# Graph message passing followed by a top-2 mixture-of-experts feed-forward layer

A Trainium2 kernel in raw Bass, and a series of changes to it. Each change is traced through the code, then its result is given.

The kernel handles 16 batches in groups of 6, 6 and 4. For each batch the vector engine normalises `xs`, the tensor engine transposes and projects it into `ps_a`, the scalar engine and the vector engine split the result into fp16 high and low halves in `haug`, and `messages` multiplies it by the cast adjacency `a16` into `ps_b`, which `aggregate` scales and adds back to `xs`. A router then picks two experts per token, ranks the tokens by matrix products, and the GPSIMD queue scatters their fp16 rows into per-expert tiles in DRAM. The expert layers run tile by tile with two-deep buffers chosen by `par`, and the results are gathered and mixed into `xs`. Every engine has its own instruction stream, and named semaphores whose thresholds are functions of the batch number `b` or the tile number `k` order them.

## The inputs

The reference program's inputs, by name, type and shape:

~~~text
x: float32 [16, 512, 128]
adj: int32 [16, 512, 512]
L0_gnn_W_msg: float32 [128, 128]
L0_gnn_W_upd: float32 [128, 128]
L0_gnn_bias: float32 [128]
L0_ffn_Wr: float32 [128, 8]
L0_ffn_br: float32 [8]
L0_ffn_ln_g: float32 [8, 128]
L0_ffn_ln_b: float32 [8, 128]
L0_ffn_W1: float32 [8, 128, 512]
L0_ffn_b1: float32 [8, 512]
L0_ffn_W2: float32 [8, 512, 128]
L0_ffn_b2: float32 [8, 128]
~~~

## The kernel

This version passes the check below.

~~~python
from contextlib import ExitStack
import concourse.bass as bass
from concourse import mybir
ALU = mybir.AluOpType
ACT = mybir.ActivationFunctionType
AX_X = mybir.AxisListType.X
F32 = mybir.dt.float32
F16 = mybir.dt.float16
I32 = mybir.dt.int32
U32 = mybir.dt.uint32
P = 128
GROUPS = (6, 6, 4)
TILE = 256
EPS = 1e-5
BIG = 3e38
RSQRT_SEED = 1597463007.0
def kernel_body(nc, x, adj, W_msg, W_upd, bias, Wr, br, ln_g, ln_b, W1, b1, W2, b2, out):
    B, S, D = x.shape
    E, _, H = W1.shape
    TB = S // P
    HB = H // P
    Q = TILE // P
    assert D == P and sum(GROUPS) == B and all(n % 2 == 0 and n > 2 for n in GROUPS)
    G = len(GROUPS)
    B0 = [sum(GROUPS[:g]) for g in range(G)]
    NTOK = [n * TB for n in GROUPS]
    NTILE = [2 * n * S // TILE + E - 1 for n in GROUPS]
    K0 = [sum(NTILE[:g]) for g in range(G)]
    NMAX = max(NTOK)
    SHIFT = TILE.bit_length() - 1
    ctx = ExitStack()
    with ctx:
        def sb(name, shape, dt):
            return ctx.enter_context(nc.sbuf_tensor(name, shape, dt))
        def psum(name, shape):
            return ctx.enter_context(nc.psum_tensor(name, shape, F32))
        def sem(name):
            return ctx.enter_context(nc.semaphore(name))
        rows_d = [nc.dram_tensor(f"rows_{g}", (NTILE[g] * TILE, 2 * D), F16, kind="Internal").ap() for g in range(G)]
        outs_d = [nc.dram_tensor(f"outs_{g}", (NTILE[g] * TILE, D), F32, kind="Internal").ap() for g in range(G)]
        ident = sb("ident", [P, P], F32)
        ident16 = sb("ident16", [P, P], F16)
        before = sb("before", [P, P], F16)
        ones16 = sb("ones16", [P, P], F16)
        ones = sb("ones", [P, NMAX * E], F32)
        desc = sb("desc", [P, E], F32)
        tile_no = sb("tile_no", [P, max(NTILE)], F32)
        wgnn = sb("wgnn", [P, 2 * D], F32)
        bias_bc = sb("bias_bc", [P, D], F32)
        wr = sb("wr", [P, E], F32)
        br_bc = sb("br_bc", [P, E], F32)
        b2_bc = sb("b2_bc", [P, E * D], F32)
        vecs = sb("vecs", [2 * E + E * HB, D], F32)
        vecsT = sb("vecsT", [P, 2 * E + E * HB], F32)
        b1p = sb("b1p", [P, E * HB], F32)
        w1s = sb("w1s", [P, 2, E * H], F16)
        w2s = sb("w2s", [P, 2, E * H], F16)
        stage1 = sb("stage1", [P, 2, H], F32)
        stage2 = sb("stage2", [P, 2, H], F32)
        zero = sb("zero", [P, 2048], F16)
        xs = sb("xs", [P, B * TB, D], F32)
        shared = sb("shared", [P, 2 * 2 * NMAX * D], F32)
        used = [0]
        def carve(words):
            used[0] += words
            assert used[0] <= 2 * 2 * NMAX * D
            return shared[:, used[0] - words:used[0]]
        adj_raw = carve(2 * TB * S).bitcast(I32).rearrange("p (a t j) -> p a t j", a=2, t=TB)
        a16 = carve(TB * S).bitcast(F16).rearrange("p (a t j) -> p a t j", a=2, t=TB)
        xn = carve(2 * TB * D).rearrange("p (a t f) -> p a t f", a=2, t=TB)
        xnT = carve(2 * TB * P).rearrange("p (a n) -> p a n", a=2)
        haug = carve(TB * (2 * D + 2)).bitcast(F16).rearrange("p (a t f) -> p a t f", a=2, t=TB)
        upd = carve(2 * TB * D).rearrange("p (a t f) -> p a t f", a=2, t=TB)
        gsum = carve(TB * D).rearrange("p (t f) -> p t f", t=TB)
        yg = shared[:].rearrange("p (a c t f) -> p a c t f", a=2, c=2, f=D)
        dmax = sb("dmax", [P, TB], F32)
        drec = sb("drec", [P, TB], F32)
        rdeg = sb("rdeg", [P, TB], F32)
        st = sb("st", [P, NMAX, 6], F32)
        mean = sb("mean", [P, NMAX], F32)
        var = sb("var", [P, NMAX], F32)
        rstd = sb("rstd", [P, NMAX], F32)
        rstd2 = sb("rstd2", [P, NMAX], F32)
        sA = sb("sA", [P, NMAX], F32)
        sB = sb("sB", [P, NMAX], F32)
        sI = sb("sI", [P, NMAX], I32)
        xh = sb("xh", [P, 2, NMAX, 2 * D], F16)
        lg = sb("lg", [P, NMAX, E], F32)
        cand = sb("cand", [P, NMAX, E], F32)
        pick1 = sb("pick1", [P, NMAX, E], F32)
        pick2 = sb("pick2", [P, NMAX, E], F32)
        top1 = sb("top1", [P, NMAX], F32)
        top2 = sb("top2", [P, NMAX], F32)
        key = sb("key", [P, NMAX], F32)
        mask = sb("mask", [P, E, NMAX], F16)
        run = sb("run", [P, E * NMAX], F32)
        pos = sb("pos", [P, E, NMAX], F32)
        cnt = sb("cnt", [P, E], F32)
        tiles_i = sb("tiles_i", [P, E], I32)
        tiles = sb("tiles", [P, E], F32)
        tend = sb("tend", [P, E], F32)
        off = sb("off", [P, E], F32)
        cmpt = sb("cmpt", [1, max(NTILE), E], F32)
        tile_exp = sb("tile_exp", [1, sum(NTILE)], I32)
        slot = sb("slot", [P, 2, B * TB], U32)
        ediff = sb("ediff", [P, NMAX], F32)
        eexp = sb("eexp", [P, NMAX], F32)
        eden = sb("eden", [P, NMAX], F32)
        wt = sb("wt", [P, 2, B * TB], F32)
        xrow = sb("xrow", [P, 2, Q * 2 * D], F16)
        xsT = sb("xsT", [P, 2, 2 * TILE], F16)
        act = sb("act", [P, 2, HB, TILE], F32)
        ht = sb("ht", [P, 2, 2, HB, TILE], F16)
        yrow = sb("yrow", [P, 2, Q, D], F32)
        ps_a = psum("ps_a", [P, HB, TILE])
        ps_b = psum("ps_b", [P, HB, TILE])
        ps_h = [ps_a, ps_b]
        ps_t = psum("ps_t", [P, 512])
        ps_y = [psum(f"ps_y{i}", [P, 512]) for i in range(2)]
        ps_w = psum("ps_w", [P, 512])
        ps_lg = ps_y[0]
        ps_t16 = ps_t[:, 0:TILE].bitcast(F16)
        const_dma = sem("const_dma")
        vecs_dma = sem("vecs_dma")
        x_loaded = [sem(f"x_loaded{g}") for g in range(G)]
        adj_loaded = [sem(f"adj_loaded{i}") for i in range(2)]
        w1_loaded = [sem(f"w1_loaded{i}") for i in range(2)]
        w2_loaded = [sem(f"w2_loaded{i}") for i in range(2)]
        zeroed = sem("zeroed")
        consts_made = sem("consts_made")
        zero_made = sem("zero_made")
        chain = sem("chain")
        adj_cast = sem("adj_cast")
        ln_ready = sem("ln_ready")
        turned = sem("turned")
        turn_copied = sem("turn_copied")
        hu_done = sem("hu_done")
        h_hi_ready = sem("h_hi_ready")
        h_ready = sem("h_ready")
        msg_done = sem("msg_done")
        deg_step = sem("deg_step")
        msg_scaled = sem("msg_scaled")
        x1_ready = sem("x1_ready")
        logits_done = sem("logits_done")
        row_hi_ready = sem("row_hi_ready")
        row_lo_ready = sem("row_lo_ready")
        mask_ready = sem("mask_ready")
        ranks_done = sem("ranks_done")
        diff_ready = sem("diff_ready")
        exp_ready = sem("exp_ready")
        routed = sem("routed")
        scattered = [sem(f"scattered{g}") for g in range(G)]
        vecs_turned = sem("vecs_turned")
        vecs_ready = sem("vecs_ready")
        w1_hi = sem("w1_hi")
        w2_hi = sem("w2_hi")
        w1_lo = sem("w1_lo")
        w2_lo = sem("w2_lo")
        b1_done = sem("b1_done")
        weights_ready = sem("weights_ready")
        rows_loaded = [sem(f"rows_loaded{i}") for i in range(2)]
        rows_turned = sem("rows_turned")
        rows_ready = sem("rows_ready")
        hid_done = sem("hid_done")
        act_ready = sem("act_ready")
        act_hi_ready = sem("act_hi_ready")
        act_lo_ready = sem("act_lo_ready")
        y_done = sem("y_done")
        y_copied = sem("y_copied")
        y_stored = [sem(f"y_stored{i}") for i in range(2)]
        gathered = [sem(f"gathered{g}") for g in range(G)]
        half_mixed = sem("half_mixed")
        mixed = sem("mixed")
        out_stored = sem("out_stored")
        PE, DVE, ACTE = mybir.EngineType.PE, mybir.EngineType.DVE, mybir.EngineType.Activation
        def batches(eng, g, step):
            b0, n = B0[g], GROUPS[g]
            step(b0, 0)
            with eng.Fori(0, (n - 2) // 2) as u:
                for p in range(2):
                    step(b0 + 1 + p + 2 * u, (1 + p) % 2)
            step(b0 + n - 1, 1)
        def ffn_tiles(eng, g, head, step):
            k0, n = K0[g], NTILE[g]
            for j in range(head):
                step(k0 + j, (k0 + j) % 2, (k0 + j) // 2)
            pairs = (n - head) // 2
            with eng.Fori(0, pairs) as u:
                for p in range(2):
                    c = k0 + head + p
                    step(c + 2 * u, c % 2, c // 2 + u)
            for j in range(head + 2 * pairs, n):
                step(k0 + j, (k0 + j) % 2, (k0 + j) // 2)
        def ffn_tiles_last_alone(eng, g, step):
            k0, n = K0[g], NTILE[g]
            head = 4 if g == 0 else 2
            head += (n - 1 - head) % 2
            for j in range(head):
                step(k0 + j, (k0 + j) % 2, (k0 + j) // 2)
            with eng.Fori(0, (n - 1 - head) // 2) as u:
                for p in range(2):
                    c = k0 + head + p
                    step(c + 2 * u, c % 2, c // 2 + u)
            step(k0 + n - 1, (k0 + n - 1) % 2, (k0 + n - 1) // 2)
        def expert_of(k, engine):
            return nc.values_load(tile_exp[0:1, bass.ds(k, 1)], engines=[engine], min_val=0, max_val=E - 1,
                                  skip_runtime_bounds_check_because="a sum of E - 1 comparisons")
        x_v = x.rearrange("b (p t) f -> p b t f", t=TB)
        out_v = out.rearrange("b (p t) f -> p b t f", t=TB)
        adj_v = adj.rearrange("b (p t) j -> p b (t j)", t=TB)
        rows_v = [r.rearrange("(j p q) c -> p j (q c)", p=P, q=Q) for r in rows_d]
        outs_v = [o.rearrange("(j p q) c -> p j (q c)", p=P, q=Q) for o in outs_d]
        block = ctx.enter_context(nc.Block())
        @block.sync
        def _(sp):
            sp.dma_start(xs[:, 0:NTOK[0], :].rearrange("p (b t) f -> p b t f", t=TB),
                         x_v[:, 0:GROUPS[0]]).then_inc(x_loaded[0], 16)
            sp.dma_start(adj_raw[:, 0].rearrange("p t j -> p (t j)"), adj_v[:, 0, :]).then_inc(adj_loaded[0], 16)
            for dst, src in ((wgnn[:, 0:D], W_msg), (wgnn[:, D:2 * D], W_upd), (wr[:], Wr),
                             (bias_bc[:], bias.rearrange("(a n) -> a n", a=1).to_broadcast((P, D))),
                             (br_bc[:], br.rearrange("(a n) -> a n", a=1).to_broadcast((P, E))),
                             (b2_bc[:], b2.rearrange("(a e) n -> a (e n)", a=1).to_broadcast((P, E * D)))):
                sp.dma_start(dst, src).then_inc(const_dma, 16)
            sp.dma_start(adj_raw[:, 1].rearrange("p t j -> p (t j)"), adj_v[:, 1, :]).then_inc(adj_loaded[1], 16)
            for dst, src in ((vecs[0:E, :], ln_g), (vecs[E:2 * E, :], ln_b),
                             (vecs[2 * E:, :], b1.rearrange("e (c p) -> (e c) p", p=P))):
                sp.dma_start(dst, src).then_inc(vecs_dma, 16)
            def load_adj(b, par):
                sp.wait_ge(adj_cast, b - 1)
                sp.dma_start(adj_raw[:, par:par + 1].rearrange("p a t j -> p a (t j)"),
                             adj_v[:, bass.ds(b, 1), :]).then_inc(adj_loaded[par], 16)
            def clear_rows(g):
                n = NTILE[g] * TILE * 2 * D
                cols = n // P
                flat = rows_d[g].rearrange("(p r) c -> p (r c)", p=P)
                at = 0
                while at < cols:
                    w = min(2048, cols - at)
                    sp.dma_start(flat[:, at:at + w], zero[:, 0:w]).then_inc(zeroed, 16)
                    at += w
            with sp.Fori(0, (GROUPS[0] - 2) // 2) as u:
                for p in range(2):
                    load_adj(2 + p + 2 * u, p)
            sp.wait_ge(zero_made, 1)
            clear_rows(0)
            for g in range(1, G):
                sp.dma_start(xs[:, TB * B0[g]:TB * B0[g] + NTOK[g], :].rearrange("p (b t) f -> p b t f", t=TB),
                             x_v[:, B0[g]:B0[g] + GROUPS[g]]).then_inc(x_loaded[g], 16)
            for p in range(2):
                load_adj(B0[1] + p, p)
            for e in range(E):
                if e >= 2:
                    sp.wait_ge(w1_lo, e - 1)
                    sp.wait_ge(w2_lo, e - 1)
                    sp.wait_ge(b1_done, e - 1)
                sp.dma_start(stage1[:, e % 2, :], W1[e]).then_inc(w1_loaded[e % 2], 16)
                sp.dma_start(stage2[:, e % 2, :].rearrange("p (c d) -> p c d", d=D),
                             W2[e].rearrange("(c p) d -> p c d", p=P)).then_inc(w2_loaded[e % 2], 16)
            for g in range(1, G):
                clear_rows(g)
            with sp.Fori(0, (B - B0[1] - 2) // 2) as u:
                for p in range(2):
                    load_adj(B0[1] + 2 + p + 2 * u, p)
            def load_rows(g, k, par):
                sp.dma_start(xrow[:, par:par + 1, :], rows_v[g][:, bass.ds(k - K0[g], 1), :])\
                    .then_inc(rows_loaded[par], 16)
            def store_y(g, k, par):
                sp.wait_ge(y_copied, k + 1)
                sp.dma_start(outs_v[g][:, bass.ds(k - K0[g], 1), :],
                             yrow[:, par:par + 1].rearrange("p a q d -> p a (q d)")).then_inc(y_stored[par], 16)
            def store_out(g):
                for b in range(B0[g], B0[g] + GROUPS[g]):
                    sp.wait_ge(mixed, b + 1)
                    sp.dma_start(out_v[:, b], xs[:, b * TB:(b + 1) * TB, :]).then_inc(out_stored, 16)
            LAG = 4
            for g in range(G):
                sp.wait_ge(scattered[g], 16 * 2 * NTOK[g])
                def step(k, par, half):
                    if not (isinstance(k, int) and k < 2):
                        sp.wait_ge(rows_turned, k - 1)
                    load_rows(g, k, par)
                    if not (isinstance(k, int) and k - K0[g] < LAG):
                        store_y(g, k - LAG, par)
                ffn_tiles(sp, g, LAG + 1, step)
                for k in range(K0[g] + NTILE[g] - LAG, K0[g] + NTILE[g]):
                    store_y(g, k, k % 2)
                if g >= 2:
                    store_out(g - 2)
            for g in range(G - 2, G):
                store_out(g)
            sp.wait_ge(out_stored, 16 * B)
        @block.gpsimd
        def _(pool):
            pool.memset(ident[:], 0.0).then_inc(consts_made, 1)
            pool.memset(ident16[:], 0.0).then_inc(consts_made, 1)
            pool.memset(before[:], 1.0).then_inc(consts_made, 1)
            pool.iota(desc[:], pattern=[[-1, E]], base=E, channel_multiplier=0,
                      allow_small_or_imprecise_dtypes=True).then_inc(consts_made, 1)
            pool.iota(tile_no[:], pattern=[[1, max(NTILE)]], base=0, channel_multiplier=0,
                      allow_small_or_imprecise_dtypes=True).then_inc(consts_made, 1)
            pool.wait_ge(consts_made, 5)
            for m in (ident, ident16):
                pool.affine_select(out=m[:], in_=m[:], compare_op=ALU.not_equal, fill=1.0, base=0,
                                   pattern=[[-1, P]], channel_multiplier=1).then_inc(consts_made, 1)
            pool.affine_select(out=before[:], in_=before[:], compare_op=ALU.is_gt, fill=0.0, base=0,
                               pattern=[[1, P]], channel_multiplier=-1).then_inc(consts_made, 1)
            n_clear = [-(-(NTILE[g] * TILE * 2 * D // P) // 2048) for g in range(G)]
            for g in range(G):
                pool.wait_ge(routed, g + 1)
                pool.wait_ge(row_hi_ready, B0[g] + GROUPS[g])
                pool.wait_ge(zeroed, 16 * (n_clear[0] if g == 0 else sum(n_clear)))
                for t in range(NTOK[g]):
                    for c in range(2):
                        pool.indirect_dma_start(
                            rows_d[g], bass.IndirectOffsetOnAxis(slot[:, c, TB * B0[g] + t:TB * B0[g] + t + 1], 0),
                            xh[:, g % 2, t, :], None).then_inc(scattered[g], 16)
            for g in range(G):
                for par in range(2):
                    pool.wait_ge(y_stored[par], 16 * ((K0[g] + NTILE[g] + 1 - par) // 2))
                if g >= 2:
                    pool.wait_ge(mixed, B0[g - 1])
                for t in range(NTOK[g]):
                    for c in range(2):
                        pool.indirect_dma_start(
                            yg[:, g % 2, c, t, :], None, outs_d[g],
                            bass.IndirectOffsetOnAxis(slot[:, c, TB * B0[g] + t:TB * B0[g] + t + 1], 0))\
                            .then_inc(gathered[g], 16)
        @block.scalar
        def _(a):
            def turn_copy(n, par):
                a.wait_ge(turned, n + 1)
                nc.scalar.activation(xnT[:, par, :], ps_t[:], ACT.Copy).then_inc(turn_copied, 1)
            for g in range(G):
                def cast(b, par):
                    a.wait_ge(adj_loaded[par], 8 * (b - par) + 16)
                    nc.scalar.activation(a16[:, par], adj_raw[:, par], ACT.Copy).then_inc(adj_cast, 1)
                def gnn(b, par):
                    a.wait_ge(hu_done, b + 1)
                    nc.scalar.activation(haug[:, par, :, 0:D], ps_a[:, :, 0:D], ACT.Copy).then_inc(h_hi_ready, 1)
                    if not (isinstance(b, int) and b == B0[g] + GROUPS[g] - 1):
                        turn_copy(b + B0[g] + 1, 1 - par)
                        if not (isinstance(b, int) and b == 0):
                            a.wait_ge(msg_done, b)
                        cast(b + 1, 1 - par)
                cast(B0[g], 0)
                turn_copy(2 * B0[g], 0)
                batches(a, g, gnn)
                def rows(b, par):
                    turn_copy(b + B0[g] + GROUPS[g], par)
                    j = (b - B0[g]) * TB
                    for t in range(TB):
                        i = nc.scalar.activation(xh[:, g % 2, bass.ds(j + t, 1), 0:D], xn[:, par, t:t + 1, :],
                                                 ACT.Copy, scale=rstd2[:, bass.ds(j + t, 1)])
                    i.then_inc(row_hi_ready, 1)
                if g >= 2:
                    a.wait_ge(scattered[g - 2], 16 * 2 * NTOK[g - 2])
                batches(a, g, rows)
                a.wait_ge(diff_ready, g + 1)
                nc.scalar.activation(eexp[:, 0:NTOK[g]], ediff[:, 0:NTOK[g]], ACT.Exp).then_inc(exp_ready, 1)
                if g == 0:
                    a.wait_ge(vecs_ready, 1)
                    for e in range(E):
                        a.wait_ge(w1_loaded[e % 2], 16 * (e // 2 + 1))
                        nc.scalar.activation(w1s[:, 0, e * H:(e + 1) * H], stage1[:, e % 2, :], ACT.Copy,
                                             scale=vecsT[:, e:e + 1]).then_inc(w1_hi, 1)
                        a.wait_ge(w2_loaded[e % 2], 16 * (e // 2 + 1))
                        nc.scalar.activation(w2s[:, 0, e * H:(e + 1) * H], stage2[:, e % 2, :],
                                             ACT.Copy).then_inc(w2_hi, 1)
            a.wait_ge(weights_ready, 1)
            def copy_rows(k, par):
                a.wait_ge(rows_turned, k + 1)
                nc.scalar.activation(xsT[:, par, :], ps_t16, ACT.Copy).then_inc(rows_ready, 1)
            for g in range(G):
                copy_rows(K0[g], K0[g] % 2)
                def step(k, par, half):
                    e = expert_of(k, ACTE)
                    for c in range(HB):
                        if c % 2 == 0:
                            a.wait_ge(hid_done, 2 * k + c // 2 + 1)
                        i = nc.scalar.activation(act[:, par, c, :], ps_h[par][:, c, :], ACT.Gelu,
                                                 bias=b1p[:, bass.ds(e * HB + c, 1)])
                        if c % 2 == 1:
                            i.then_inc(act_ready, 1)
                    if not (isinstance(k, int) and k == K0[g] + NTILE[g] - 1):
                        copy_rows(k + 1, 1 - par)
                ffn_tiles_last_alone(a, g, step)
        @block.tensor
        def _(pe):
            pe.wait_ge(consts_made, 8)
            pe.wait_ge(const_dma, 16 * 6)
            def turn(n, par):
                pe.wait_ge(ln_ready, n + 1)
                if not (isinstance(n, int) and n == 0):
                    pe.wait_ge(turn_copied, n)
                for t in range(TB):
                    i = pe.transpose(ps_t[:, t * P:(t + 1) * P], xn[:, par, t, :], ident[:])
                i.then_inc(turned, 1)
            for g in range(G):
                def messages(b, par):
                    pe.wait_ge(h_ready, b + 1)
                    pe.wait_ge(msg_scaled, b + 1)
                    pe.wait_ge(adj_cast, b + 1)
                    for t in range(TB):
                        for i in range(TB):
                            a_it = a16[:, par, i, :].rearrange("p (q t) -> p t q", t=TB)[:, t, :]
                            hi = (ps_b[:, t, 0:D + 1], haug[:, par, i, 0:D + 1])
                            lo = (ps_b[:, t, 0:D], haug[:, par, i, D + 2:2 * D + 2])
                            first, last = (hi, lo) if i < TB - 1 else (lo, hi)
                            pe.matmul(first[0], a_it, first[1], start=(i == 0), stop=False)
                            m = pe.matmul(last[0], a_it, last[1], start=False, stop=(i == TB - 1))
                    m.then_inc(msg_done, 1)
                def gnn(b, par):
                    pe.wait_ge(turn_copied, b + B0[g] + 1)
                    if not (isinstance(b, int) and b == B0[g]):
                        pe.wait_ge(h_ready, b)
                    for t in range(TB):
                        m = pe.matmul(ps_a[:, t, :], xnT[:, par, t * P:(t + 1) * P], wgnn[:], start=True, stop=True)
                    m.then_inc(hu_done, 1)
                    if not (isinstance(b, int) and b == B0[g] + GROUPS[g] - 1):
                        turn(b + B0[g] + 1, 1 - par)
                    if not (isinstance(b, int) and b == B0[g]):
                        messages(b - 1, 1 - par)
                turn(2 * B0[g], 0)
                batches(pe, g, gnn)
                messages(B0[g] + GROUPS[g] - 1, 1)
                def logits(b, par):
                    pe.wait_ge(turn_copied, b + B0[g] + GROUPS[g] + 1)
                    for t in range(TB):
                        m = pe.matmul(ps_lg[:, bass.ds(((b - B0[g]) * TB + t) * E, E)],
                                      xnT[:, par, t * P:(t + 1) * P], wr[:], start=True, stop=True)
                    m.then_inc(logits_done, 1)
                def router(b, par):
                    turn(b + B0[g] + GROUPS[g], par)
                    if not (isinstance(b, int) and b == B0[g]):
                        logits(b - 1, 1 - par)
                batches(pe, g, router)
                logits(B0[g] + GROUPS[g] - 1, 1)
                pe.wait_ge(mask_ready, g + 1)
                n = E * NTOK[g]
                mk = mask[:].rearrange("p e t -> p (e t)")[:, 0:n]
                pe.matmul(ps_y[1][:, 0:n], before[:], mk, start=True, stop=True)
                pe.matmul(ps_w[:, 0:n], ones16[:], mk, start=True, stop=True).then_inc(ranks_done, 1)
                if g == 0:
                    pe.wait_ge(vecs_dma, 48)
                    nv = 2 * E + E * HB
                    pe.transpose(ps_t[:, 0:nv], vecs[:], ident[0:nv, 0:nv]).then_inc(vecs_turned, 1)
                    pe.wait_ge(vecs_ready, 1)
                    pe.wait_ge(routed, 1)
                    for e in range(E):
                        pe.wait_ge(w1_loaded[e % 2], 16 * (e // 2 + 1))
                        for c in range(HB):
                            m = pe.matmul(ps_w[:, e * HB + c:e * HB + c + 1], stage1[:, e % 2, c * P:(c + 1) * P],
                                          vecsT[:, E + e:E + e + 1], start=True, stop=True)
                        m.then_inc(b1_done, 1)
                    pe.wait_ge(weights_ready, 1)
            pe.wait_ge(routed, G)
            def turn_rows(k, par, half):
                pe.wait_ge(rows_loaded[par], 16 * half + 16)
                for part in range(2):
                    for q in range(Q):
                        c = (part * Q + q) * P
                        i = pe.transpose(ps_t16[:, c:c + P], xrow[:, par, (q * 2 + part) * D:(q * 2 + part + 1) * D],
                                         ident16[:])
                i.then_inc(rows_turned, 1)
            HALVES = ((0, 0), (0, 1), (1, 0))
            def down(k, par):
                e = expert_of(k, PE)
                for q in range(Q):
                    for c in range(HB):
                        if q == 0 and c % 2 == 0:
                            pe.wait_ge(act_lo_ready, 2 * k + c // 2 + 1)
                        for w, d in HALVES:
                            m = pe.matmul(ps_y[par][:, q * D:(q + 1) * D], ht[:, par, d, c, q * P:(q + 1) * P],
                                          w2s[:, w, bass.ds(e * H + c * P, D)],
                                          start=(c == 0 and (w, d) == (0, 0)), stop=(c == HB - 1 and w == 1))
                m.then_inc(y_done, 1)
            for g in range(G):
                turn_rows(K0[g], K0[g] % 2, K0[g] // 2)
                def step(k, par, half):
                    pe.wait_ge(rows_ready, k + 1)
                    e = expert_of(k, PE)
                    for c in range(HB):
                        for w, d in HALVES:
                            m = pe.matmul(ps_h[par][:, c, :], w1s[:, w, bass.ds(e * H + c * P, P)],
                                          xsT[:, par, d * TILE:(d + 1) * TILE], start=((w, d) == (0, 0)), stop=(w == 1))
                        if c % 2 == 1:
                            m.then_inc(hid_done, 1)
                    if not (isinstance(k, int) and k == K0[g] + NTILE[g] - 1):
                        turn_rows(k + 1, 1 - par, half + par)
                    if not (isinstance(k, int) and k == K0[g]):
                        down(k - 1, 1 - par)
                ffn_tiles_last_alone(pe, g, step)
                last = K0[g] + NTILE[g] - 1
                down(last, last % 2)
        @block.vector
        def _(v):
            steps = [0]
            def link(ins):
                steps[0] += 1
                ins.then_inc(chain, 1)
                v.wait_ge(chain, steps[0])
            def statistics(n, j0):
                with v.Fori(0, n // TB) as u:
                    for t in range(TB):
                        i = v.bn_stats(st[:, bass.ds(u * TB + t, 1), :].rearrange("p a s -> p (a s)"),
                                       xs[:, bass.ds(j0 + u * TB + t, 1), :].rearrange("p a f -> p (a f)"))
                v.drain()
                v.tensor_tensor(sA[:, 0:n], st[:, 0:n, 1], st[:, 0:n, 4], ALU.subtract)
                v.tensor_tensor(mean[:, 0:n], st[:, 0:n, 1], st[:, 0:n, 4], ALU.add)
                link(v.tensor_tensor(var[:, 0:n], st[:, 0:n, 2], st[:, 0:n, 5], ALU.add))
                v.scalar_tensor_tensor(out=sB[:, 0:n], in0=sA[:, 0:n], scalar=0.25, in1=sA[:, 0:n],
                                       op0=ALU.mult, op1=ALU.mult)
                link(v.tensor_scalar(mean[:, 0:n], mean[:, 0:n], 0.5, None, ALU.mult))
                link(v.scalar_tensor_tensor(out=var[:, 0:n], in0=var[:, 0:n], scalar=1.0 / D, in1=sB[:, 0:n],
                                            op0=ALU.mult, op1=ALU.add))
                inv_sqrt(rstd, var, n)
            def inv_sqrt(y, val, n):
                link(v.tensor_scalar(sA[:, 0:n], val[:, 0:n], EPS, None, ALU.add))
                link(v.tensor_scalar(sI[:, 0:n], sA[:, 0:n].bitcast(I32), 1, None, ALU.logical_shift_right))
                link(v.tensor_scalar(y[:, 0:n].bitcast(I32), sI[:, 0:n], -1.0, RSQRT_SEED, ALU.mult, ALU.add))
                for _ in range(4):
                    link(v.tensor_tensor(sB[:, 0:n], y[:, 0:n], y[:, 0:n], ALU.mult))
                    link(v.scalar_tensor_tensor(out=sB[:, 0:n], in0=sB[:, 0:n], scalar=-0.5, in1=sA[:, 0:n],
                                                op0=ALU.mult, op1=ALU.mult))
                    link(v.scalar_tensor_tensor(out=y[:, 0:n], in0=sB[:, 0:n], scalar=1.5, in1=y[:, 0:n],
                                                op0=ALU.add, op1=ALU.mult))
            def normalise(n, par, j, jg):
                if not (isinstance(n, int) and n < 2):
                    v.wait_ge(turned, n - 1)
                for t in range(TB):
                    i = v.tensor_scalar(xn[:, par, t:t + 1, :], xs[:, bass.ds(j + t, 1), :],
                                        mean[:, bass.ds(jg + t, 1)], rstd[:, bass.ds(jg + t, 1)],
                                        ALU.subtract, ALU.mult)
                i.then_inc(ln_ready, 1)
            v.memset(zero[:].bitcast(I32), 0).then_inc(zero_made, 1)
            v.memset(gsum[:, 0, 0:1], 0.0).then_inc(msg_scaled, 1)
            v.memset(ones16[:], 1.0).then_inc(row_lo_ready, 1)
            v.memset(ones[:], 1.0).then_inc(x1_ready, 1)
            for par in range(2):
                i = v.memset(haug[:, par, :, D:D + 1], 1.0)
            link(i)
            for g in range(G):
                b0, nb, nt, j0 = B0[g], GROUPS[g], NTOK[g], TB * B0[g]
                v.wait_ge(x_loaded[g], 16)
                if g == 0:
                    v.wait_ge(const_dma, 16 * 6)
                statistics(nt, j0)
                normalise(2 * b0, 0, j0, 0)
                def aggregate(b, par):
                    v.wait_ge(msg_done, b + 1)
                    v.tensor_scalar(dmax[:], ps_b[:, :, D], 1.0, None, ALU.max).then_inc(deg_step, 1)
                    v.wait_ge(deg_step, 3 * b + 1)
                    v.reciprocal(drec[:], dmax[:]).then_inc(deg_step, 1)
                    v.wait_ge(deg_step, 3 * b + 2)
                    v.scalar_tensor_tensor(out=rdeg[:], in0=ps_b[:, :, D], scalar=0.0, in1=drec[:],
                                           op0=ALU.is_gt, op1=ALU.mult).then_inc(deg_step, 1)
                    v.wait_ge(deg_step, 3 * b + 3)
                    v.wait_ge(x1_ready, b + 1)
                    for t in range(TB):
                        i = v.scalar_tensor_tensor(out=gsum[:, t, :], in0=ps_b[:, t, 0:D], scalar=rdeg[:, t:t + 1],
                                                   in1=upd[:, par, t, :], op0=ALU.mult, op1=ALU.add)
                    i.then_inc(msg_scaled, 1)
                    v.wait_ge(msg_scaled, b + 2)
                    v.scalar_tensor_tensor(out=xs[:, bass.ds(b * TB, TB), :], in0=gsum[:], scalar=0.0,
                                           in1=xs[:, bass.ds(b * TB, TB), :], op0=ALU.max, op1=ALU.add)\
                        .then_inc(x1_ready, 1)
                def gnn(b, par):
                    if not (isinstance(b, int) and b == b0 + nb - 1):
                        normalise(b + b0 + 1, 1 - par, (b + 1) * TB, (b + 1 - b0) * TB)
                    v.wait_ge(h_hi_ready, b + 1)
                    v.tensor_tensor(haug[:, par, :, D + 2:2 * D + 2], ps_a[:, :, 0:D], haug[:, par, :, 0:D],
                                    ALU.subtract)
                    v.tensor_tensor(upd[:, par], ps_a[:, :, D:2 * D],
                                    bias_bc[:].rearrange("p (a f) -> p a f", a=1).to_broadcast((P, TB, D)), ALU.add)\
                        .then_inc(h_ready, 1)
                    if not (isinstance(b, int) and b == b0):
                        aggregate(b - 1, 1 - par)
                batches(v, g, gnn)
                aggregate(b0 + nb - 1, 1)
                v.drain()
                statistics(nt, j0)
                link(v.tensor_tensor(sB[:, 0:nt], rstd[:, 0:nt], rstd[:, 0:nt], ALU.mult))
                link(v.tensor_tensor(var[:, 0:nt], var[:, 0:nt], sB[:, 0:nt], ALU.mult))
                inv_sqrt(rstd2, var, nt)
                def low(b, par):
                    v.wait_ge(row_hi_ready, b + 1)
                    j = (b - b0) * TB
                    for t in range(TB):
                        i = v.scalar_tensor_tensor(out=xh[:, g % 2, bass.ds(j + t, 1), D:2 * D],
                                                   in0=xn[:, par, t:t + 1, :], scalar=rstd2[:, bass.ds(j + t, 1)],
                                                   in1=xh[:, g % 2, bass.ds(j + t, 1), 0:D],
                                                   op0=ALU.mult, op1=ALU.subtract)
                    i.then_inc(row_lo_ready, 1)
                if g >= 2:
                    v.wait_ge(scattered[g - 2], 16 * 2 * NTOK[g - 2])
                def router(b, par):
                    if not (isinstance(b, int) and b == b0):
                        v.wait_ge(row_lo_ready, b)
                    normalise(b + b0 + nb, par, b * TB, (b - b0) * TB)
                    if not (isinstance(b, int) and b == b0):
                        low(b - 1, 1 - par)
                batches(v, g, router)
                low(b0 + nb - 1, 1)
                v.wait_ge(logits_done, b0 + nb)
                L, C, O1, O2 = (m[:, 0:nt, :] for m in (lg, cand, pick1, pick2))
                m1, m2, kk = (m[:, 0:nt] for m in (top1, top2, key))
                def over_e(m):
                    return m.rearrange("p (t a) -> p t a", a=1).to_broadcast((P, nt, E))
                def over_t(m):
                    return m.rearrange("p (a e) -> p a e", a=1).to_broadcast((P, nt, E))
                link(v.tensor_tensor(L, ps_lg[:, 0:nt * E].rearrange("p (t e) -> p t e", e=E), over_t(br_bc[:]), ALU.add))
                for top, onehot in ((m1, O1), (m2, O2)):
                    link(v.tensor_reduce(top, L, AX_X, ALU.max))
                    link(v.tensor_tensor(C, L, over_e(top), ALU.is_equal))
                    link(v.tensor_tensor(C, C, over_t(desc[:]), ALU.mult))
                    link(v.tensor_reduce(kk, C, AX_X, ALU.max))
                    link(v.tensor_tensor(onehot, over_t(desc[:]), over_e(kk), ALU.is_equal))
                    if onehot is O1:
                        link(v.scalar_tensor_tensor(out=L, in0=O1, scalar=-BIG, in1=L, op0=ALU.mult, op1=ALU.add))
                v.tensor_tensor(ediff[:, 0:nt], m2, m1, ALU.subtract).then_inc(diff_ready, 1)
                n = E * nt
                mk = mask[:].rearrange("p e t -> p (e t)")[:, 0:n].rearrange("p (e t) -> p e t", e=E)
                v.tensor_tensor(mk, O1.rearrange("p t e -> p e t"), O2.rearrange("p t e -> p e t"), ALU.add)\
                    .then_inc(mask_ready, 1)
                ex, ed = eexp[:, 0:nt], eden[:, 0:nt]
                v.wait_ge(exp_ready, g + 1)
                link(v.tensor_scalar(ed, ex, 1.0, None, ALU.add))
                link(v.reciprocal(wt[:, 0, j0:j0 + nt], ed))
                link(v.tensor_tensor(wt[:, 1, j0:j0 + nt], ex, wt[:, 0, j0:j0 + nt], ALU.mult))
                v.wait_ge(ranks_done, g + 1)
                rn = run[:, 0:n].rearrange("p (e t) -> p e t", e=E)
                ps = pos[:].rearrange("p e t -> p (e t)")[:, 0:n].rearrange("p (e t) -> p e t", e=E)
                link(v.tensor_tensor_scan(run[:, 0:n], ones[:, 0:n], ps_w[:, 0:n], 0.0, ALU.mult, ALU.add))
                link(v.tensor_copy(tend[:], rn[:, :, nt - 1]))
                link(v.tensor_tensor(rn, rn, ps_w[:, 0:n].rearrange("p (e t) -> p e t", e=E), ALU.subtract))
                link(v.tensor_tensor(cnt[:], tend[:], rn[:, :, 0], ALU.subtract))
                link(v.tensor_scalar(tiles_i[:], cnt[:], float(TILE - 1), None, ALU.add))
                link(v.tensor_scalar(tiles_i[:], tiles_i[:], SHIFT, None, ALU.logical_shift_right))
                link(v.tensor_copy(tiles[:], tiles_i[:]))
                link(v.tensor_tensor_scan(tend[:], ones[:, 0:E], tiles[:], 0.0, ALU.mult, ALU.add))
                link(v.tensor_tensor(off[:], tend[:], tiles[:], ALU.subtract))
                link(v.scalar_tensor_tensor(out=off[:], in0=off[:], scalar=float(TILE), in1=rn[:, :, 0],
                                            op0=ALU.mult, op1=ALU.subtract))
                link(v.tensor_tensor(ps, rn, off[:].rearrange("p (e a) -> p e a", a=1).to_broadcast((P, E, nt)), ALU.add))
                link(v.tensor_tensor(ps, ps, ps_y[1][:, 0:n].rearrange("p (e t) -> p e t", e=E), ALU.add))
                for c, onehot in ((0, O1), (1, O2)):
                    link(v.tensor_tensor(C, onehot, ps.rearrange("p e t -> p t e"), ALU.mult))
                    link(v.tensor_reduce(kk, C, AX_X, ALU.add))
                    link(v.tensor_copy(slot[:, c, j0:j0 + nt], kk))
                ntile = NTILE[g]
                cm = cmpt[:, 0:ntile, 0:E - 1]
                link(v.tensor_tensor(cm, tile_no[0:1, 0:ntile].rearrange("p (k a) -> p k a", a=1)
                                     .to_broadcast((1, ntile, E - 1)),
                                     tend[0:1, 0:E - 1].rearrange("p (a e) -> p a e", a=1)
                                     .to_broadcast((1, ntile, E - 1)), ALU.is_ge))
                link(v.tensor_reduce(eden[0:1, 0:ntile] if ntile <= NMAX else run[0:1, 0:ntile], cm, AX_X, ALU.add))
                v.tensor_copy(tile_exp[0:1, K0[g]:K0[g] + ntile],
                              eden[0:1, 0:ntile] if ntile <= NMAX else run[0:1, 0:ntile]).then_inc(routed, 1)
                if g == 0:
                    v.wait_ge(vecs_turned, 1)
                    v.tensor_copy(vecsT[:], ps_t[:, 0:2 * E + E * HB]).then_inc(vecs_ready, 1)
                    v.wait_ge(vecs_ready, 1)
                    for e in range(E):
                        v.wait_ge(w1_hi, e + 1)
                        v.scalar_tensor_tensor(out=w1s[:, 1, e * H:(e + 1) * H], in0=stage1[:, e % 2, :],
                                               scalar=vecsT[:, e:e + 1], in1=w1s[:, 0, e * H:(e + 1) * H],
                                               op0=ALU.mult, op1=ALU.subtract).then_inc(w1_lo, 1)
                        v.wait_ge(w2_hi, e + 1)
                        v.tensor_tensor(w2s[:, 1, e * H:(e + 1) * H], stage2[:, e % 2, :],
                                        w2s[:, 0, e * H:(e + 1) * H], ALU.subtract).then_inc(w2_lo, 1)
                    v.wait_ge(b1_done, E)
                    v.tensor_tensor(b1p[:], ps_w[:, 0:E * HB], vecsT[:, 2 * E:2 * E + E * HB], ALU.add)\
                        .then_inc(weights_ready, 1)
            v.wait_ge(routed, G)
            def copy_y(k, par, half):
                e = expert_of(k, DVE)
                if not (isinstance(k, int) and k < 2):
                    v.wait_ge(y_stored[par], 16 * half)
                v.wait_ge(y_done, k + 1)
                v.tensor_tensor(yrow[:, par], ps_y[par][:, 0:Q * D].rearrange("p (q d) -> p q d", q=Q),
                                b2_bc[:, bass.ds(e * D, D)].rearrange("p (a d) -> p a d", a=1)
                                .to_broadcast((P, Q, D)), ALU.add).then_inc(y_copied, 1)
            def mix(g):
                v.wait_ge(gathered[g], 16 * 2 * NTOK[g])
                for b in range(B0[g], B0[g] + GROUPS[g]):
                    for c in range(2):
                        for t in range(TB):
                            j = b * TB + t
                            i = v.scalar_tensor_tensor(out=xs[:, j, :], in0=yg[:, g % 2, c, j - TB * B0[g], :],
                                                       scalar=wt[:, c, j:j + 1], in1=xs[:, j, :],
                                                       op0=ALU.mult, op1=ALU.add)
                        if c == 0:
                            i.then_inc(half_mixed, 1)
                            v.wait_ge(half_mixed, b + 1)
                    i.then_inc(mixed, 1)
            for g in range(G):
                def step(k, par, half):
                    for h in range(2):
                        v.wait_ge(act_ready, 2 * k + h + 1)
                        v.tensor_copy(ht[:, par, 0, 2 * h:2 * h + 2, :], act[:, par, 2 * h:2 * h + 2, :])\
                            .then_inc(act_hi_ready, 1)
                        v.wait_ge(act_hi_ready, 2 * k + h + 1)
                        v.tensor_tensor(ht[:, par, 1, 2 * h:2 * h + 2, :], act[:, par, 2 * h:2 * h + 2, :],
                                        ht[:, par, 0, 2 * h:2 * h + 2, :], ALU.subtract).then_inc(act_lo_ready, 1)
                    if not (isinstance(k, int) and k == K0[g]):
                        copy_y(k - 1, 1 - par, half - (1 - par))
                ffn_tiles_last_alone(v, g, step)
                last = K0[g] + NTILE[g] - 1
                copy_y(last, last % 2, last // 2)
                if g >= 1:
                    mix(g - 1)
            mix(G - 1)
_INS = ['x', 'adj', 'L0_gnn_W_msg', 'L0_gnn_W_upd', 'L0_gnn_bias', 'L0_ffn_Wr', 'L0_ffn_br', 'L0_ffn_ln_g',
        'L0_ffn_ln_b', 'L0_ffn_W1', 'L0_ffn_b1', 'L0_ffn_W2', 'L0_ffn_b2']
def kernel(**inputs):
    import numpy as np
    import concourse.bacc as bacc
    from concourse import mybir as mb
    from concourse.bass_utils import run_bass_kernel_spmd
    nc = bacc.Bacc("TRN2", target_bir_lowering=False, num_devices=1)
    arrays, args = {}, []
    for name in _INS:
        a = np.ascontiguousarray(inputs[name])
        arrays[f"in_{name}"] = a
        args.append(nc.dram_tensor(f"in_{name}", a.shape, mb.dt.from_np(a.dtype), kind="ExternalInput").ap())
    out = nc.dram_tensor("out", inputs["x"].shape, mb.dt.float32, kind="ExternalOutput").ap()
    kernel_body(nc, *args, out)
    r = run_bass_kernel_spmd(nc, [arrays], core_ids=[0])
    return r.results[0]["out"]
~~~

## The check

Each version is built for the chip and then run in the instruction-level simulator with its race detector on. The run must end, and the outputs must be finite and agree with the reference within bounds. A version can fail by a data race (a PSUM bank conflict among them), a semaphore race, a deadlock, NaN or inf, wrong values, a read of memory that it has not written, or a refusal by the build. The simulator fills memory that was never written with NaN and refuses most reads of bytes that still belong to an earlier tile.

## Change 1, to the kernel above

This one passes the check and is taken as given; a later change starts from it.

~~~diff
--- before.py
+++ after.py
@@ -331,19 +331,12 @@
                 a.wait_ge(turned, n + 1)
                 nc.scalar.activation(xnT[:, par, :], ps_t[:], ACT.Copy).then_inc(turn_copied, 1)
             for g in range(G):
-                def cast(b, par):
+                def gnn(b, par):
                     a.wait_ge(adj_loaded[par], 8 * (b - par) + 16)
                     nc.scalar.activation(a16[:, par], adj_raw[:, par], ACT.Copy).then_inc(adj_cast, 1)
-                def gnn(b, par):
+                    turn_copy(b + B0[g], par)
                     a.wait_ge(hu_done, b + 1)
                     nc.scalar.activation(haug[:, par, :, 0:D], ps_a[:, :, 0:D], ACT.Copy).then_inc(h_hi_ready, 1)
-                    if not (isinstance(b, int) and b == B0[g] + GROUPS[g] - 1):
-                        turn_copy(b + B0[g] + 1, 1 - par)
-                        if not (isinstance(b, int) and b == 0):
-                            a.wait_ge(msg_done, b)
-                        cast(b + 1, 1 - par)
-                cast(B0[g], 0)
-                turn_copy(2 * B0[g], 0)
                 batches(a, g, gnn)
                 def rows(b, par):
                     turn_copy(b + B0[g] + GROUPS[g], par)
@@ -410,17 +403,13 @@
                             m = pe.matmul(last[0], a_it, last[1], start=False, stop=(i == TB - 1))
                     m.then_inc(msg_done, 1)
                 def gnn(b, par):
+                    turn(b + B0[g], par)
+                    if not (isinstance(b, int) and b == B0[g]):
+                        messages(b - 1, 1 - par)
                     pe.wait_ge(turn_copied, b + B0[g] + 1)
-                    if not (isinstance(b, int) and b == B0[g]):
-                        pe.wait_ge(h_ready, b)
                     for t in range(TB):
                         m = pe.matmul(ps_a[:, t, :], xnT[:, par, t * P:(t + 1) * P], wgnn[:], start=True, stop=True)
                     m.then_inc(hu_done, 1)
-                    if not (isinstance(b, int) and b == B0[g] + GROUPS[g] - 1):
-                        turn(b + B0[g] + 1, 1 - par)
-                    if not (isinstance(b, int) and b == B0[g]):
-                        messages(b - 1, 1 - par)
-                turn(2 * B0[g], 0)
                 batches(pe, g, gnn)
                 messages(B0[g] + GROUPS[g] - 1, 1)
                 def logits(b, par):
@@ -555,7 +544,6 @@
                     v.scalar_tensor_tensor(out=rdeg[:], in0=ps_b[:, :, D], scalar=0.0, in1=drec[:],
                                            op0=ALU.is_gt, op1=ALU.mult).then_inc(deg_step, 1)
                     v.wait_ge(deg_step, 3 * b + 3)
-                    v.wait_ge(x1_ready, b + 1)
                     for t in range(TB):
                         i = v.scalar_tensor_tensor(out=gsum[:, t, :], in0=ps_b[:, t, 0:D], scalar=rdeg[:, t:t + 1],
                                                    in1=upd[:, par, t, :], op0=ALU.mult, op1=ALU.add)
@@ -565,14 +553,14 @@
                                            in1=xs[:, bass.ds(b * TB, TB), :], op0=ALU.max, op1=ALU.add)\
                         .then_inc(x1_ready, 1)
                 def gnn(b, par):
-                    if not (isinstance(b, int) and b == b0 + nb - 1):
-                        normalise(b + b0 + 1, 1 - par, (b + 1) * TB, (b + 1 - b0) * TB)
                     v.wait_ge(h_hi_ready, b + 1)
                     v.tensor_tensor(haug[:, par, :, D + 2:2 * D + 2], ps_a[:, :, 0:D], haug[:, par, :, 0:D],
                                     ALU.subtract)
                     v.tensor_tensor(upd[:, par], ps_a[:, :, D:2 * D],
                                     bias_bc[:].rearrange("p (a f) -> p a f", a=1).to_broadcast((P, TB, D)), ALU.add)\
                         .then_inc(h_ready, 1)
+                    if not (isinstance(b, int) and b == b0 + nb - 1):
+                        normalise(b + b0 + 1, 1 - par, (b + 1) * TB, (b + 1 - b0) * TB)
                     if not (isinstance(b, int) and b == b0):
                         aggregate(b - 1, 1 - par)
                 batches(v, g, gnn)
~~~

## Change 2, on top of change 1

~~~diff
--- before.py
+++ after.py
@@ -193,13 +193,13 @@
                 step(k0 + j, (k0 + j) % 2, (k0 + j) // 2)
         def ffn_tiles_last_alone(eng, g, step):
             k0, n = K0[g], NTILE[g]
-            head = 4 if g == 0 else 2
-            head += (n - 1 - head) % 2
-            for j in range(head):
+            step(k0, k0 % 2, k0 // 2)
+            rest = (n - 2) % 2
+            for j in range(1, 1 + rest):
                 step(k0 + j, (k0 + j) % 2, (k0 + j) // 2)
-            with eng.Fori(0, (n - 1 - head) // 2) as u:
+            with eng.Fori(0, (n - 2) // 2) as u:
                 for p in range(2):
-                    c = k0 + head + p
+                    c = k0 + 1 + rest + p
                     step(c + 2 * u, c % 2, c // 2 + u)
             step(k0 + n - 1, (k0 + n - 1) % 2, (k0 + n - 1) // 2)
         def expert_of(k, engine):
@@ -333,6 +333,8 @@
             for g in range(G):
                 def gnn(b, par):
                     a.wait_ge(adj_loaded[par], 8 * (b - par) + 16)
+                    if not (isinstance(b, int) and b < 2):
+                        a.wait_ge(msg_done, b - 1)
                     nc.scalar.activation(a16[:, par], adj_raw[:, par], ACT.Copy).then_inc(adj_cast, 1)
                     turn_copy(b + B0[g], par)
                     a.wait_ge(hu_done, b + 1)
@@ -391,7 +393,8 @@
             for g in range(G):
                 def messages(b, par):
                     pe.wait_ge(h_ready, b + 1)
-                    pe.wait_ge(msg_scaled, b + 1)
+                    if not (isinstance(b, int) and b == 0):
+                        pe.wait_ge(msg_scaled, b)
                     pe.wait_ge(adj_cast, b + 1)
                     for t in range(TB):
                         for i in range(TB):
@@ -522,7 +525,6 @@
                                         ALU.subtract, ALU.mult)
                 i.then_inc(ln_ready, 1)
             v.memset(zero[:].bitcast(I32), 0).then_inc(zero_made, 1)
-            v.memset(gsum[:, 0, 0:1], 0.0).then_inc(msg_scaled, 1)
             v.memset(ones16[:], 1.0).then_inc(row_lo_ready, 1)
             v.memset(ones[:], 1.0).then_inc(x1_ready, 1)
             for par in range(2):
@@ -544,11 +546,12 @@
                     v.scalar_tensor_tensor(out=rdeg[:], in0=ps_b[:, :, D], scalar=0.0, in1=drec[:],
                                            op0=ALU.is_gt, op1=ALU.mult).then_inc(deg_step, 1)
                     v.wait_ge(deg_step, 3 * b + 3)
+                    v.wait_ge(x1_ready, b + 1)
                     for t in range(TB):
                         i = v.scalar_tensor_tensor(out=gsum[:, t, :], in0=ps_b[:, t, 0:D], scalar=rdeg[:, t:t + 1],
                                                    in1=upd[:, par, t, :], op0=ALU.mult, op1=ALU.add)
                     i.then_inc(msg_scaled, 1)
-                    v.wait_ge(msg_scaled, b + 2)
+                    v.wait_ge(msg_scaled, b + 1)
                     v.scalar_tensor_tensor(out=xs[:, bass.ds(b * TB, TB), :], in0=gsum[:], scalar=0.0,
                                            in1=xs[:, bass.ds(b * TB, TB), :], op0=ALU.max, op1=ALU.add)\
                         .then_inc(x1_ready, 1)
~~~

The change peels fewer tiles in `ffn_tiles_last_alone`, adds a `msg_done` wait before the cast, restores the `x1_ready` wait, and lowers the `msg_scaled` thresholds by one with its seeding memset removed. Two things are to be checked: whether every `msg_scaled` wait matches the increments issued before it, and whether looped early tiles get the right `y_stored` thresholds and parities in `copy_y`.

`msg_scaled` now rises only at the end of the `gsum` loop, once per batch. Before `messages(b, par)` the batches 0 to `b - 1` supply `b` increments, which is what `pe.wait_ge(msg_scaled, b)` asks for; for batch 0, whose call is inside the loop, the threshold evaluates to 0. In `aggregate` the batch's own increment makes `b + 1`, equal to the new wait. `x1_ready` has 1 from the memset of `ones` plus `b`, equal to its `b + 1`. The added `msg_done` wait at `b - 1` asks for `messages(b - 2, par)`, which the tensor engine issues ahead of the `hu_done` that the scalar engine already passed.

The tiles count `1 + rest + 2 * ((n - 2) // 2) + 1`, which is `n` for either parity. First and last tiles stay Python integers, so the tests on `K0[g]` and `K0[g] + NTILE[g] - 1` still act. Step 1 calls `copy_y` with parity 0 and half 0, step 2 with parity 1 and half 0, so their waits on `y_stored`, where these steps are looped, ask for 0. Step 3 asks parity 0 for 16, the store of tile 0. Since `c + 2 * u` keeps the parity of `c`, later halves follow `k // 2`.

Verdict: it passes the check.

Result: the version passed the check.

## Change 3, to the kernel above

~~~diff
--- before.py
+++ after.py
@@ -410,17 +410,13 @@
                             m = pe.matmul(last[0], a_it, last[1], start=False, stop=(i == TB - 1))
                     m.then_inc(msg_done, 1)
                 def gnn(b, par):
+                    turn(b + B0[g], par)
+                    if not (isinstance(b, int) and b == B0[g]):
+                        messages(b - 1, 1 - par)
                     pe.wait_ge(turn_copied, b + B0[g] + 1)
-                    if not (isinstance(b, int) and b == B0[g]):
-                        pe.wait_ge(h_ready, b)
                     for t in range(TB):
                         m = pe.matmul(ps_a[:, t, :], xnT[:, par, t * P:(t + 1) * P], wgnn[:], start=True, stop=True)
                     m.then_inc(hu_done, 1)
-                    if not (isinstance(b, int) and b == B0[g] + GROUPS[g] - 1):
-                        turn(b + B0[g] + 1, 1 - par)
-                    if not (isinstance(b, int) and b == B0[g]):
-                        messages(b - 1, 1 - par)
-                turn(2 * B0[g], 0)
                 batches(pe, g, gnn)
                 messages(B0[g] + GROUPS[g] - 1, 1)
                 def logits(b, par):
@@ -565,14 +561,14 @@
                                            in1=xs[:, bass.ds(b * TB, TB), :], op0=ALU.max, op1=ALU.add)\
                         .then_inc(x1_ready, 1)
                 def gnn(b, par):
-                    if not (isinstance(b, int) and b == b0 + nb - 1):
-                        normalise(b + b0 + 1, 1 - par, (b + 1) * TB, (b + 1 - b0) * TB)
                     v.wait_ge(h_hi_ready, b + 1)
                     v.tensor_tensor(haug[:, par, :, D + 2:2 * D + 2], ps_a[:, :, 0:D], haug[:, par, :, 0:D],
                                     ALU.subtract)
                     v.tensor_tensor(upd[:, par], ps_a[:, :, D:2 * D],
                                     bias_bc[:].rearrange("p (a f) -> p a f", a=1).to_broadcast((P, TB, D)), ALU.add)\
                         .then_inc(h_ready, 1)
+                    if not (isinstance(b, int) and b == b0 + nb - 1):
+                        normalise(b + b0 + 1, 1 - par, (b + 1) * TB, (b + 1 - b0) * TB)
                     if not (isinstance(b, int) and b == b0):
                         aggregate(b - 1, 1 - par)
                 batches(v, g, gnn)
~~~

The change has the tensor engine's `gnn` transpose its own batch and run `messages(b - 1, 1 - par)` before the `ps_a` matmuls, and moves `normalise` after `h_ready`, leaving the scalar engine's code alone. Two things are to be checked: whether the waits of the three engines' `gnn` steps form no cycle, and whether `ps_a` has been fully read before the next batch's matmuls overwrite it.

In step `b` the tensor engine needs `ln_ready` for `turn`, and `h_ready`, `msg_scaled` and `adj_cast` at `b` for `messages(b - 1, 1 - par)`. The vector engine's step `b - 1` raises `h_ready`, normalises batch `b`, then aggregates batch `b - 2`, which with the seeding memset makes `msg_scaled` equal `b`. That aggregate awaits `msg_done` at `b - 1`, given by the tensor engine's step `b - 1`. The cast of batch `b - 1` ends the scalar engine's step `b - 2` or opens the group. The scalar engine's step `b - 1` raises `h_hi_ready` before its `turn_copy` of batch `b`, so the vector engine can normalise batch `b` first. Its `msg_done` wait asks for messages placed ahead of a `hu_done` it has passed. The scalar engine's `turn_copy` of batch `b` waits for the `turn` at the head of the tensor engine's step `b`, which needs only `ln_ready` and an earlier `turn_copied`; every other wait points to an earlier step or line, so no cycle forms.

`ps_a` is read by the scalar copy, the vector subtraction and the `upd` addition, which carries `h_ready`. The subtraction is ahead in a strict FIFO queue, and both follow `h_hi_ready`. `messages(b - 1, 1 - par)` waits for `h_ready` at `b` ahead of the new matmuls. At a later group's start, the closing `messages` call of the group before has already made that wait.

Verdict: it passes the check.

Result: the version passed the check.

## Change 4, on top of change 2

~~~diff
--- before.py
+++ after.py
@@ -393,8 +393,7 @@
             for g in range(G):
                 def messages(b, par):
                     pe.wait_ge(h_ready, b + 1)
-                    if not (isinstance(b, int) and b == 0):
-                        pe.wait_ge(msg_scaled, b)
+                    pe.wait_ge(msg_scaled, b + 1)
                     pe.wait_ge(adj_cast, b + 1)
                     for t in range(TB):
                         for i in range(TB):
~~~

The change makes `messages` wait for `msg_scaled` at `b + 1` for every batch, in place of `b` for every batch but the first. Two things are to be checked: whether `msg_scaled` can reach `b + 1` before `messages(b, par)` has run, and whether `aggregate` has read `ps_b` for batch `b - 1` before `messages(b, par)` overwrites it.

In the version it starts from, `msg_scaled` rises only on the last `gsum` write of `aggregate`, once per batch, and no memset seeds it. `messages(0, 0)` is called in the tensor engine's step 1 and now asks for `msg_scaled` 1. The first increment belongs to `aggregate(0, 0)`, which begins with `v.wait_ge(msg_done, b + 1)`, and `msg_done` 1 is raised by the last matmul of `messages(0, 0)`. The call waits for a result of its own. Behind it the `ps_a` matmuls of batch 1 are not issued, so `hu_done` stays at 1. The scalar engine's step 1 stops at its wait for `hu_done` 2, so `h_hi_ready` stays at 1. The vector engine's step 1 stops at `h_hi_ready` 2, before it calls `aggregate(0, 0)`. All three engines are held in one circle.

For `ps_b`, the last reads of batch `b - 1` are in the `gsum` loop, whose last write makes `msg_scaled` equal `b`. A count of `b` therefore already orders those reads before `messages(b, par)` overwrites the banks. The threshold `b + 1` includes that, and also asks for the batch's own aggregate. No race arises here; the wait is unsatisfiable from the first batch.

Verdict: it deadlocks.

Result: the version deadlocked.

~~~text
DeadlockException: Deadlock detected!
simulate(): machine quiescent with 8 timeline(s) still parked — deadlock:
  Core 0: DVE waits for ACT, ACT waits for PE, PE waits for DVE.
  The program has branches, so an instruction said to be still to come may never run.
  Core 0: DVE is stuck at I-5792 (TensorTensor, kernel.py:559): h_hi_ready (Sem120) is 1 and must be >= 2. ACT I-1244 (Activation, kernel.py:341) would add 1, but ACT is stuck at it; 10 more instructions would add to it.
  Core 0: ACT is stuck at I-1244 (Activation, kernel.py:341): hu_done (Sem119) is 1 and must be >= 2. PE I-2429 (Matmult, kernel.py:413) would add 1, but comes 36 instructions after I-2392, where PE is stuck; 10 more instructions would add to it.
[cut]
~~~
